# A change to a kernel

A Trainium2 kernel in raw Bass. Each change is traced through the code before it is run; then its result is given, and at the end why.

## The inputs

From the reference program:

~~~python
kernel_name = 'mk_perceiver_d2_seqx_r2_c17fb3'
~~~

The reference program's inputs, by name, type and shape:

~~~text
x: float32 [16, 64, 512]
ctx_1024: float32 [16, 512, 512]
mask_Bx1x1xS2_fk0: float32 [16, 1, 1, 512]
L0_xattn_Wq: float32 [512, 512]
L0_xattn_bq: float32 [512]
L0_xattn_Wk: float32 [512, 512]
L0_xattn_bk: float32 [512]
L0_xattn_Wv: float32 [512, 512]
L0_xattn_bv: float32 [512]
L0_xattn_Wo: float32 [512, 512]
L0_xattn_bo: float32 [512]
L0_attn_key: float32 [4, 512, 512]
L0_attn_value: float32 [4, 512, 512]
L0_attn_time_maa_x: float32 [512]
L0_attn_time_maa_w: float32 [512]
L0_attn_time_maa_k: float32 [512]
L0_attn_time_maa_v: float32 [512]
L0_attn_time_maa_r: float32 [512]
L0_attn_time_maa_w1: float32 [512, 128]
L0_attn_time_maa_w2: float32 [4, 32, 512]
L0_attn_time_decay: float32 [512]
L0_attn_time_decay_w1: float32 [512, 64]
L0_attn_time_decay_w2: float32 [64, 512]
L0_attn_time_faaaa: float32 [8, 64]
L0_attn_W_r: float32 [512, 512]
L0_attn_W_k: float32 [512, 512]
L0_attn_W_v: float32 [512, 512]
L0_attn_W_o: float32 [512, 512]
L0_attn_ln_w: float32 [512]
L0_attn_ln_b: float32 [512]
L0_ffn_w_gate: float32 [1408, 512]
L0_ffn_w_up: float32 [1408, 512]
L0_ffn_w_down: float32 [512, 1408]
L1_attn_q_Wv: float32 [8, 64, 64]
L1_attn_q_Wr: float32 [7, 64, 64]
L1_attn_q_Wl: float32 [7, 64, 64]
L1_attn_q_b: float32 [512]
L1_attn_k_Wv: float32 [8, 64, 64]
L1_attn_k_Wr: float32 [7, 64, 64]
L1_attn_k_Wl: float32 [7, 64, 64]
L1_attn_k_b: float32 [512]
L1_attn_v_Wv: float32 [8, 64, 64]
L1_attn_v_Wr: float32 [7, 64, 64]
L1_attn_v_Wl: float32 [7, 64, 64]
L1_attn_v_b: float32 [512]
L1_attn_o_Wv: float32 [8, 64, 64]
L1_attn_o_Wr: float32 [7, 64, 64]
L1_attn_o_Wl: float32 [7, 64, 64]
L1_attn_o_b: float32 [512]
L1_ffn_w_gate: float32 [2048, 512]
L1_ffn_w_up: float32 [2048, 512]
L1_ffn_w_down: float32 [512, 2048]
~~~

## The kernel

This version passes the check below. Parts that the changes do not touch are left out, as marked.

~~~python
import itertools
import numpy as np
import concourse.bass as bass
from concourse import mybir
F32 = mybir.dt.float32
BF16 = mybir.dt.bfloat16
I32 = mybir.dt.int32
F32R = mybir.dt.float32r
ALU = mybir.AluOpType
ACT = mybir.ActivationFunctionType
AX = mybir.AxisListType
P = 128
B, T, D = 16, 64, 512
# ... lines 14 to 20 left out
KC = KEYS // P
# ... lines 22 to 54 left out
def load_constants(sp, g, d, w):
    x = d.ins['x'].rearrange("b t d -> (b t) d").rearrange("(n p) d -> p n d", p=P)
    for i in range(X_PARTS):
        n = slice(i * (TILES // X_PARTS), (i + 1) * (TILES // X_PARTS))
# ... lines 59 to 82 left out
class Quantiser:
    def __init__(self, nc, tmp):
        self.nc, self.tmp = nc, tmp
    def __call__(self, q, out, src, n):
# ... lines 87 to 90 left out
        if q == 0:
            return v.tensor_reduce(amax, blocks(src), AX.X, ALU.max, apply_absolute_value=True)
# ... lines 93 to 111 left out
class TokenQuantiser:
    def __init__(self, nc):
        self.nc = nc
    def __call__(self, q, t, at, x, large, out, n):
# ... lines 116 to 119 left out
        if q == 0:
            return v.tensor_reduce(amax, blocks(x), AX.X, ALU.max, apply_absolute_value=True)
# ... lines 122 to 131 left out
        if q == 6:
            return v.scalar_tensor_tensor(out, large, LEAST_LARGE, x, ALU.max, ALU.subtract)
# ... lines 134 to 144 left out
WHOLE = 1.5 * 2.0 ** 23
# ... lines 146 to 149 left out
def layernorm(nc, g, tag, out_t, scale=1.0, loads=None, first=False, known=0):
    s = lambda n: g.sems.take(f"{tag}_{n}")
    stats_done, aggr_done, var_eps, std_done, rstd_done = s("stats"), s("aggr"), s("var_eps"), s("std"), s("rstd")
    normed, turned, copied = s("normed"), s("turned"), s("turned_copied")
    rows_of = lambda t: (out_t[:, :, t * P:(t + 1) * P], g.bank[t][:, :].rearrange("p (c n) -> p c n", c=CH))
    with nc.Block() as block:
# ... lines 156 to 160 left out
        def _(dve):
# ... lines 162 to 174 left out
            for t in range(TILES):
                nc.vector.tensor_scalar(g.XN[:, t, :], g.X[:, t, :], g.mean_var[:, t, 0:1], g.rstd[:, 2, t:t + 1],
                                        ALU.subtract, ALU.mult).then_inc(normed, 1)
            for t in VECTOR_TILES:
                dve.wait_ge(turned, t + 1)
# ... lines 180 to 182 left out
        def _(act):
            act.wait_ge(var_eps, 1)
            nc.scalar.activation(g.rstd[:, 1, :], g.rstd[:, 0, :], ACT.Sqrt).then_inc(std_done, 1)
            for t in range(TILES):
                if t not in VECTOR_TILES:
                    act.wait_ge(turned, t + 1)
# ... lines 189 to 191 left out
        def _(pe):
# ... lines 193 to 196 left out
            for t in range(TILES):
# ... lines 198 to 201 left out
                last.then_inc(turned, 1)
# ... lines 203 to 206 left out
def opening(nc, g, d, w):
# ... lines 208 to 218 left out
    with nc.Block() as block:
# ... lines 220 to 223 left out
        def _(pool):
            nc.gpsimd.memset(w.ones[:, :], 1.0).then_inc(w.ones_done, 1)
            for i, (weight, lower) in enumerate(((w.Wk, w.lower_k), (w.Wv, w.lower_v))):
                pool.wait_ge(w.upper_done, i + 1)
                nc.gpsimd.tensor_tensor(lower[:, :, :], weight[:, :, :], w.raw_upper[i], ALU.subtract).then_inc(w.lower_done, 1)
# ... lines 229 to 267 left out
        def _(act):
            for half in range(2):
                tiles = slice(half * HALF_TILES, (half + 1) * HALF_TILES)
# ... lines 271 to 282 left out
        def _(dve):
            def normalise(half):
# ... lines 285 to 296 left out
                for t in range(lo, hi):
                    nc.vector.tensor_scalar(g.XN[:, t, :], g.X[:, t, :], g.mean_var[:, t, 0:1], g.rstd[:, 2, t:t + 1],
                                            ALU.subtract, ALU.mult).then_inc(normed, 1)
# ... lines 300 to 303 left out
            def context_lower(c):
                dve.wait_ge(w.ctxt_ready, c + 1)
                nc.vector.tensor_tensor(w.ctxT_lower[0][:, c, :], w.whole[0][:, c, :], w.ctxT[0][:, c, :].bitcast(F32),
                                        ALU.subtract).then_inc(w.ctx_lower, 1)
# ... lines 308 to 359 left out
def projected_attention(nc, g, d, w):
# ... lines 361 to 372 left out
    heads_done, x_done, bias_added, stats_done = s_("heads_done"), s_("x_done"), s_("bias_added"), s_("stats")
# ... lines 374 to 382 left out
    def emptied(what, b, i):
        if what == "out":
            return x_done, 2 * b + i + 1
# ... lines 386 to 388 left out
    with nc.Block() as block:
        @block.sync
        def _(sp):
# ... lines 392 to 397 left out
            def pieces(it, k):
                part = slice(it * WEIGHT_PIECE, (it + 1) * WEIGHT_PIECE)
# ... lines 400 to 455 left out
        def _(pe):
# ... lines 457 to 461 left out
            def key(b, p):
# ... lines 463 to 469 left out
                cols = slice(p * P, (p + 1) * P)
# ... lines 471 to 476 left out
            def value(b, p):
# ... lines 478 to 480 left out
                cols = slice(p * P, (p + 1) * P)
# ... lines 482 to 487 left out
            def scores(b, half):
                tokens = slice(b * T, (b + 1) * T)
# ... lines 490 to 493 left out
                for e in range(2):
                    for r in range(4):
                        rows = slice(32 * r, 32 * r + 32)
# ... lines 497 to 630 left out
        def _(dve):
# ... lines 632 to 636 left out
            def context_lower(b, c):
# ... lines 638 to 641 left out
                nc.vector.tensor_tensor(w.ctxT_lower[b % 2][:, c, :], w.whole[b % 2][:, c, :],
                                        w.ctxT[b % 2][:, c, :].bitcast(F32), ALU.subtract).then_inc(ctx_lower, 1)
# ... lines 644 to 663 left out
            def add_out(t, j):
                cols = slice(j * 256, (j + 1) * 256)
                bank, full, count = filled("out", t, j)
                if j == 0:
                    dve.wait_ge(bias_added, t + 1)
                dve.wait_ge(full, count)
                nc.vector.tensor_tensor(g.X[:, t, cols], g.X[:, t, cols], bank[:, 0:256], ALU.add).then_inc(x_done, 1)
# ... lines 671 to 679 left out
            def magnitudes(b, s):
# ... lines 681 to 687 left out
                nc.vector.tensor_reduce(w.abs_part[:, i:i + 1], w.abs_piece[:, :], AX.X, ALU.add,
                                        apply_absolute_value=True).then_inc(abs_step, 1)
# ... lines 690 to 692 left out
            def rounding(n):
                part = w.abs_piece[:, :]
                dve.wait_ge(round_loaded, 16 * (n + 1))
                nc.vector.tensor_scalar(part, part, g.inv_mean[:, n % 3:n % 3 + 1], WHOLE, ALU.mult, ALU.add).then_inc(round_step, 1)
                dve.wait_ge(round_step, 2 * n + 1)
                nc.vector.tensor_scalar(part, part, WHOLE - 1, WHOLE + 1, ALU.max, ALU.min).then_inc(round_step, 1)
# ... lines 699 to 701 left out
                nc.vector.tensor_scalar(w.round_out[:, :], part, WHOLE, None, ALU.subtract).then_inc(round_done, 1)
# ... lines 703 to 710 left out
            def moments(t):
                dve.wait_ge(x_done, 2 * t + 2)
# ... lines 713 to 725 left out
            for b in range(LAST):
# ... lines 727 to 745 left out
                if b % 2 == 0 and b > 0:
                    add_out(b // 2 - 1, 0)
# ... lines 748 to 753 left out
                if b % 2 == 0 and b > 0:
                    add_out(b // 2 - 1, 1)
# ... lines 756 to 775 left out
            add_out(TILES - 1, 0)
            add_out(TILES - 1, 1)
# ... lines 778 to 793 left out
def cross_attention(nc, g, d, w, loads, zeros):
# ... lines 795 to 800 left out
    inverted, heads_done, x_done, zeroed = s_("inverted"), s_("heads_done"), s_("x_done"), s_("zeroed")
# ... lines 802 to 806 left out
    last_summed, last_stats, last_aggr, last_eps, last_std, last_rstd, last_normed, last_turned, last_copied = (
        s_(f"last_{n}") for n in ("summed", "stats", "aggr", "eps", "std", "rstd", "normed", "turned", "copied"))
    prob = lambda k, r: w.prob[4 * (k % 2) + r]
    turned = lambda k, r: w.PT[4 * (k % 2) + r]
    with nc.Block() as block:
# ... lines 812 to 825 left out
        def _(pool):
# ... lines 827 to 830 left out
            for t in range(TILES):
                pool.wait_ge(heads_done, 2 * t + 2)
                nc.gpsimd.tensor_tensor(g.X[:, t, :], g.X[:, t, :], w.heads[t % 2][:, :], ALU.add).then_inc(x_done, 1)
        @block.tensor
        def _(pe):
            def scores(k):
# ... lines 837 to 841 left out
                for e in range(2):
                    c = 2 * half + e
                    for r in range(4):
                        rows = slice(32 * r, 32 * r + 32)
# ... lines 846 to 861 left out
            def half_product(k):
# ... lines 863 to 871 left out
                for e in range(2):
                    c = 2 * half + e
                    for kc in range(KC):
                        for r in range(4):
                            h = head_of(half, e, r)
                            last = nc.tensor.matmul(pv[32 * r:32 * r + 32, c * T:(c + 1) * T],
                                                    w.ctx[b % 4][:, kc, h * HD:(h + 1) * HD],
                                                    turned(k, r)[:, kc * P + e * T:kc * P + (e + 1) * T],
# ... lines 880 to 915 left out
        def _(act):
# ... lines 917 to 921 left out
            def turned_copy(k, r):
# ... lines 923 to 925 left out
                nc.scalar.activation(turned(k, r)[:, :], probt[(4 * k + r) % 3][:, :], ACT.Copy).then_inc(scalar_copied, 1)
# ... lines 927 to 954 left out
        def _(dve):
# ... lines 956 to 963 left out
            def turned_copy(k, r):
# ... lines 965 to 967 left out
                nc.vector.tensor_copy(turned(k, r)[:, :], probt[(4 * k + r) % 3][:, :]).then_inc(vector_copied, 1)
            def finish_heads(b):
                t, tokens = b // 2, slice(b % 2 * T, (b % 2 + 1) * T)
# ... lines 971 to 976 left out
                if b % 2 == 0 and t >= 2:
                    dve.wait_ge(x_done, t - 1)
                for e in range(2):
                    rows = slice(e * T, (e + 1) * T)
# ... lines 981 to 985 left out
            def moments(t):
                dve.wait_ge(x_done, t + 1)
# ... lines 988 to 995 left out
            def early_normalise():
# ... lines 997 to 999 left out
                for t in range(EARLY_TILES):
                    nc.vector.tensor_scalar(g.XN[:, t, :], g.X[:, t, :], g.mean_var[:, t, 0:1], g.rstd[:, 2, t:t + 1],
                                            ALU.subtract, ALU.mult).then_inc(normed, 1)
# ... lines 1003 to 1015 left out
            nc.vector.tensor_scalar(g.XN[:, final, :], g.X[:, final, :], g.mean_var[:, final, 0:1], g.rstd[:, 2, final:TILES],
                                    ALU.subtract, ALU.mult).then_inc(last_normed, 1)
# ... lines 1018 to 1034 left out
def time_mix_loads(nc, g, d, w):
# ... lines 1036 to 1038 left out
    def loads(sp):
# ... lines 1040 to 1043 left out
        for i in range(2):
            part = slice(i * DECAY_LORA, (i + 1) * DECAY_LORA)
# ... lines 1046 to 1058 left out
def level_products(nc, w, bank, level, m):
    r = w.XX if level == 0 else w.rT
    for i in range(2):
        for h in range(WHEADS):
            rows = slice(h % 2 * WHD, (h % 2 + 1) * WHD)
            at = (4 * i + h // 2) * T
            for e in range(2):
                tok = slice((2 * m + i) * P + e * T, (2 * m + i) * P + (e + 1) * T)
# ... lines 1067 to 1100 left out
def time_mix(nc, g, w, loads, late_load):
# ... lines 1102 to 1117 left out
    place = lambda j: (j % CH, slice(j // CH * 512, (j // CH + 1) * 512))
# ... lines 1119 to 1122 left out
    with nc.Block() as block:
# ... lines 1124 to 1139 left out
        def _(dve):
# ... lines 1141 to 1153 left out
            def normalise(t):
                nc.vector.tensor_scalar(g.XN[:, t, :], g.X[:, t, :], g.mean_var[:, t, 0:1], g.rstd[:, 2, t:t + 1],
                                        ALU.subtract, ALU.mult).then_inc(normed, 1)
            def shift(j):
# ... lines 1158 to 1161 left out
                nc.vector.tensor_tensor(xx[:, :, 1:T], x[:, :, 0:T - 1], x[:, :, 1:T], ALU.subtract).then_inc(shifted, 1)
# ... lines 1163 to 1176 left out
            def rest_of_weight():
                dve.wait_ge(weight_upper, 1)
                nc.vector.tensor_tensor(w.W_r_lower[:, :, :], w.W_r[:, :, :], w.W_r_upper[:, :, :].bitcast(F32),
                                        ALU.subtract).then_inc(weight_lower, 1)
            def rest_of_key_weight():
                dve.wait_ge(key_weight_upper, 1)
                nc.vector.tensor_tensor(w.W_k_lower[:, :, :], w.W_k[:, :, :], w.W_k_upper[:, :, :].bitcast(F32),
                                        ALU.subtract).then_inc(key_weight_lower, 1)
            def rest_of_key_mix(c):
                dve.wait_ge(k_upper, c + 1)
                nc.vector.tensor_tensor(w.k_lower[:, c, HALF:TOK], w.mixed[1][:, c, HALF:TOK], w.k_upper[c].bitcast(F32),
                                        ALU.subtract).then_inc(k_lower, 1)
            def rest_of_mix(j):
                c, tok = place(j)
                dve.wait_ge(r_upper, j + 1)
                nc.vector.tensor_tensor(w.r_lower[:, c, tok], w.mixed[3][:, c, tok], upper_piece(j).bitcast(F32),
                                        ALU.subtract).then_inc(r_lower, 1)
            def value(t):
# ... lines 1195 to 1197 left out
                nc.vector.tensor_reduce(w.moments[:, 0, t, :], heads(bank[:, :]), AX.X, ALU.add).then_inc(value_summed, 1)
# ... lines 1199 to 1202 left out
                nc.vector.tensor_tensor(heads(g.XN[:, t, :]), heads(bank[:, :]),
                                        w.moments[:, 1, t, :].unsqueeze(2).to_broadcast([P, WHEADS, WHD]),
                                        ALU.subtract).then_inc(values_done, 1)
# ... lines 1206 to 1271 left out
        def _(pe):
# ... lines 1273 to 1290 left out
            def mix(f, j):
# ... lines 1292 to 1294 left out
                rows = slice(f * MIX, (f + 1) * MIX)
# ... lines 1296 to 1301 left out
            def late_key(j):
                c, tok = place(j)
                cols = slice(c * P, (c + 1) * P)
# ... lines 1305 to 1311 left out
            def receptance(j):
                c, tok = place(j)
                cols = slice(c * P, (c + 1) * P)
# ... lines 1315 to 1325 left out
            def low_decay(half):
                tok = slice(half * 512, (half + 1) * 512)
                pe.wait_ge(mix_done[0], 4 * half + 4)
                product(f"low{half}", [(w.decay_w1[:, kc, :], w.mixed[0][:, kc, tok]) for kc in range(CH)])
            def decay(half):
                pe.wait_ge(*emptied(f"low{half}"))
                for c in range(CH):
                    rows = slice(c % 2 * DECAY_LORA, (c % 2 + 1) * DECAY_LORA)
# ... lines 1334 to 1499 left out
def wkv(nc, g, w, loads, tokens_w):
# ... lines 1501 to 1504 left out
    turned, turned_copied, out_full, x_done = s("turned"), s("turned_copied"), s("out_full"), s("x_done")
    stats_done = s("x_stats")
    first_aggr, first_eps, first_std, first_rstd, first_normed, first_step = (
        s(f"first_{n}") for n in ("aggr", "eps", "std", "rstd", "normed", "step"))
    heads = lambda ap: ap.rearrange("p (h n) -> p h n", n=WHD)
    spread = lambda ap: ap.unsqueeze(2).to_broadcast([P, WHEADS, WHD])
    with nc.Block() as block:
# ... lines 1512 to 1516 left out
        def _(pe):
# ... lines 1518 to 1523 left out
            def outputs(t):
                if t >= TILES // 2:
                    pe.wait_ge(level_taken, 4 * (LEVELS - EARLY_LEVELS - 1) + (t - 4) // 2 * 2 + 2)
                for h in range(WHEADS):
                    for e in range(2):
                        rows = slice(e * T, (e + 1) * T)
# ... lines 1530 to 1532 left out
            def turn(t):
# ... lines 1534 to 1536 left out
                last.then_inc(turned, 1)
            def out_product(t):
# ... lines 1539 to 1542 left out
                last.then_inc(out_full, 1)
# ... lines 1544 to 1567 left out
        def _(act):
# ... lines 1569 to 1574 left out
            def turned_copy(t):
                act.wait_ge(turned, t + 1)
# ... lines 1577 to 1601 left out
        def _(dve):
# ... lines 1603 to 1611 left out
            def variance(t):
                dve.wait_ge(squared, t + 1)
                nc.vector.tensor_reduce(w.moments[:, 0, t, :], heads(w.AT[:, t, :]), AX.X, ALU.add).then_inc(var_done, 1)
# ... lines 1615 to 1623 left out
            def add_out(t):
                dve.wait_ge(out_full, t + 1)
                nc.vector.tensor_tensor(g.X[:, t, :], g.X[:, t, :], g.bank[t][:, :], ALU.add).then_inc(x_done, 1)
            def moments(t):
                dve.wait_ge(x_done, t + 1)
# ... lines 1629 to 1636 left out
            def first_normalise():
# ... lines 1638 to 1640 left out
                nc.vector.tensor_scalar(tokens_w.xq[:, :], g.X[:, 0, :], g.mean_var[:, 0, 0:1], g.rstd[:, 2, 0:1],
                                        ALU.subtract, ALU.mult).then_inc(first_normed, 1)
# ... lines 1643 to 1648 left out
            behind = {2: [(normalise, 0), (variance, 2), (normalise, 1)],
                      3: [(variance, 3), (normalise, 2)], 4: [(normalise, 3), (add_out, 0)], 5: [(add_out, 1)],
                      6: [(add_out, 2), (first_variance, 0)]}
# ... lines 1652 to 1661 left out
            for t in range(4, TILES + 5):
# ... lines 1663 to 1666 left out
                if t == 5:
                    add_out(3)
# ... lines 1669 to 1676 left out
                if t >= 9:
                    add_out(t - 5)
# ... lines 1679 to 1693 left out
def fp4_layer(nc, g, w, late_loads):
# ... lines 1695 to 1698 left out
    gate_up_full, silu_done, hidden_done = s("gate_up_full"), s("silu_done"), s("hidden_done")
    h_upper, h_lower, down_upper, down_lower = s("h_upper"), s("h_lower"), s("down_upper"), s("down_lower")
    xq_sized, h_sized = s("xq_sized"), s("h_sized")
    step, turn_full, out_full, x_done = s("step"), s("turn_full"), s("out_full"), s("x_done")
    stats_done, aggr_done, var_eps, std_done, rstd_done = (s(f"ln_{n}") for n in ("stats", "aggr", "var_eps", "std", "rstd"))
    head_aggr, head_eps, head_std, head_rstd, head_normed, rows_turned, rows_copied = (
        s(f"head_{n}") for n in ("aggr", "eps", "std", "rstd", "normed", "turned", "copied"))
    R = len(N0)
    gate, up, work = g.bank[0:3], g.bank[3:6], g.bank[6:8]
    LAST_OUT, HEAD_BANKS = work[0], up + gate + [work[1]]
# ... lines 1709 to 1721 left out
    hidden_bank = lambda t, r: gate[r] if t == LAST else (gate[0], up[0], gate[1])[r]
    with nc.Block() as block:
# ... lines 1724 to 1728 left out
        def _(pool):
            pool.wait_ge(rstd_done, 1)
            for t in range(2, TILES):
                pool.wait_ge(xq_full, t)
                nc.gpsimd.tensor_scalar(w.xq[:, :], g.X[:, t, :], g.mean_var[:, t, 0:1], g.rstd[:, 2, t:t + 1],
                                        ALU.subtract, ALU.mult).then_inc(xq_ready, 1)
        @block.tensor
        def _(pe):
# ... lines 1737 to 1773 left out
            def three_products(t, bank, upper, lower, r, kc):
                at, n = N0[r]
                cols = slice(at, at + n)
# ... lines 1777 to 1788 left out
            def first_up():
                pe.wait_ge(up_lower, IC0)
                n = 0
                for r in range(R):
                    for kc in range(CH):
                        last = three_products(0, up[r], w.up_upper, w.up_lower, r, kc)
# ... lines 1795 to 1802 left out
            def gate_up(t):
# ... lines 1804 to 1806 left out
                for r in range(R):
                    pe.wait_ge(hidden_done, (t - 1) * R + r + 1)
                    for bank, upper, lower in ((gate[r], w.gate_upper, w.gate_lower), (up[r], w.up_upper, w.up_lower)):
# ... lines 1810 to 1812 left out
            def turn_hidden(t):
                pe.wait_ge(step, (t + 1) * TOKEN_STEPS)
                for r, (at, n) in enumerate(N0):
                    pe.wait_ge(hidden_done, (t + 1) * R + (1, 1, 2)[r])
# ... lines 1817 to 1819 left out
                    ins.then_inc(turn_full, 1)
# ... lines 1821 to 1830 left out
            def out_product(t):
                if t > 0:
                    pe.wait_ge(x_done, t)
# ... lines 1834 to 1837 left out
                lower_products(work[1]).then_inc(out_full, 1)
            def last_tile():
                pe.wait_ge(h_lower, LAST * R)
                for r, (at, n) in enumerate(N0):
                    pe.wait_ge(step, LAST * TOKEN_STEPS + PIECE_DONE[r])
# ... lines 1843 to 1845 left out
                    ins.then_inc(turn_full, 1)
# ... lines 1847 to 1849 left out
                lower_products(LAST_OUT).then_inc(out_full, 1)
                pe.wait_ge(x_done, LAST)
# ... lines 1852 to 1871 left out
        def _(act):
# ... lines 1873 to 1883 left out
            def silu(t, r):
                at, n = N0[r]
                act.wait_ge(gate_up_full, t * R + r + 1)
                if t > 0:
                    act.wait_ge(hidden_done, (t - 1) * R + r + 1)
                else:
                    act.wait_ge(down_turned, DOWNS)
                nc.scalar.activation(w.silu[:, at:at + n], gate[r][:, 0:n], ACT.Silu).then_inc(silu_done, 1)
            def upper_hidden(t, r):
                act.wait_ge(turn_full, t * R + r + 1)
                if r == 0 and t > 0:
                    act.wait_ge(out_full, t)
# ... lines 1896 to 1899 left out
            def hidden_sizes(at, n, scaled):
                act.wait_ge(step, scaled)
# ... lines 1902 to 1918 left out
            for r in range(R):
                silu(0, r)
            for t in range(LAST):
# ... lines 1922 to 1924 left out
                for r in range(R):
                    silu(t + 1, r)
# ... lines 1927 to 1941 left out
        def _(dve):
            quantise = TokenQuantiser(nc)
            def gate_rest(r):
                dve.wait_ge(gate_upper, r + 1)
                cols = slice(r * P, (r + 1) * P)
                nc.vector.tensor_tensor(w.gate_lower[:, :, cols], chunks(gate_turn_bank(r)[:, :]),
                                        w.gate_upper[:, :, cols].bitcast(F32), ALU.subtract).then_inc(gate_lower, 1)
            def up_rest(r):
# ... lines 1950 to 1952 left out
                cols = slice(r * P, (r + 1) * P)
                nc.vector.tensor_tensor(w.up_lower[:, :, cols], chunks(up_turn_bank(r)[:, :]),
                                        w.up_upper[:, :, cols].bitcast(F32), ALU.subtract).then_inc(up_lower, 1)
            def down_rest(n):
# ... lines 1957 to 1960 left out
                nc.vector.tensor_tensor(w.down_lower[:, at // P:(at + width) // P, r * P:(r + 1) * P],
                                        chunks(down_turn_bank(n)[:, 0:width]), down_upper_block(r, at, width).bitcast(F32),
                                        ALU.subtract).then_inc(down_lower, 1)
            def lower_tokens(t):
                dve.wait_ge(x_upper, t + 1)
                nc.vector.tensor_tensor(w.x_lower[t % 2][:, :, :], work[0][:, :].rearrange("p (c n) -> p c n", c=CH),
                                        w.x_upper[t % 2][:, :, :].bitcast(F32), ALU.subtract).then_inc(x_lower, 1)
# ... lines 1968 to 1974 left out
            def second_tile():
# ... lines 1976 to 1979 left out
                nc.vector.tensor_scalar(w.xq[:, :], g.X[:, 1, :], g.mean_var[:, 1, 0:1], g.rstd[:, 2, 1:2],
                                        ALU.subtract, ALU.mult).then_inc(xq_ready, 1)
# ... lines 1982 to 1992 left out
            def product(t, r):
                at, n = N0[r]
                if t > 0:
                    dve.wait_ge(step, t * TOKEN_STEPS)
                dve.wait_ge(silu_done, t * R + r + 1)
                nc.vector.tensor_tensor(w.h[:, at:at + n], w.silu[:, at:at + n], up[r][:, 0:n], ALU.mult).then_inc(hidden_done, 1)
            def scale_hidden(at, n, base):
                for q in range(SCALED):
                    if base + q > 0:
                        dve.wait_ge(step, base + q)
                    quantise(q, w.hidden_scales, at, w.h[:, at:at + n], w.hq[:, at:at + n], w.hq[:, at:at + n], n).then_inc(step, 1)
            def round_hidden(at, n, base, sized):
                dve.wait_ge(h_sized, sized)
                for q in range(SCALED, TOKEN_STEPS):
                    dve.wait_ge(step, base + q - SCALED)
                    quantise(q, w.hidden_scales, at, w.h[:, at:at + n], w.hq[:, at:at + n], w.hq[:, at:at + n], n).then_inc(step, 1)
            def scale_tile(t):
                dve.wait_ge(hidden_done, t * R + R)
                if t > 0:
                    dve.wait_ge(turn_full, t * R)
# ... lines 2013 to 2015 left out
            def scale_piece(r):
                at, n = N0[r]
                dve.wait_ge(hidden_done, LAST * R + r + 1)
                if r == 0:
                    dve.wait_ge(turn_full, LAST * R)
# ... lines 2021 to 2024 left out
            def lower_hidden(t, r):
                at, n = N0[r]
                dve.wait_ge(h_upper, t * R + r + 1)
                nc.vector.tensor_tensor(w.h_lower[:, at:at + n], hidden_bank(t, r)[:, 0:n], hidden_part(r).bitcast(F32),
                                        ALU.subtract).then_inc(h_lower, 1)
            def add_out(t):
                dve.wait_ge(out_full, t + 1)
                nc.vector.tensor_tensor(g.X[:, t, :], g.X[:, t, :], work[1][:, :], ALU.add).then_inc(x_done, 1)
                dve.wait_ge(x_done, t + 1)
                nc.vector.bn_stats(g.stats[:, t, :], g.X[:, t, :]).then_inc(stats_done, 1)
            def head_normalise():
# ... lines 2036 to 2044 left out
                for t in range(HEAD_TILES):
                    nc.vector.tensor_scalar(w.head[:, t, :], g.X[:, t, :], g.mean_var[:, t, 0:1], g.rstd[:, 2, t:t + 1],
                                            ALU.subtract, ALU.mult).then_inc(head_normed, 1)
# ... lines 2048 to 2064 left out
            for t in range(LAST):
# ... lines 2066 to 2071 left out
                if t > 0:
                    add_out(t - 1)
# ... lines 2074 to 2084 left out
            add_out(LAST - 1)
# ... lines 2086 to 2095 left out
def band_window(kc):
    lo, hi = max(kc * P - 64, 0), min(kc * P + 192, D)
    return slice(lo, hi), slice(lo - kc * P + 64, hi - kc * P + 64)
# ... lines 2099 to 2117 left out
def sparse_stage(nc, g, w, loads, tokens_w):
# ... lines 2119 to 2125 left out
    out_full, x_done, moments_done, value_copied = s("out_full"), s("x_done"), s("moments"), s("value_copied")
    known_aggr, known_eps, known_std, known_rstd, known_normed, early_normed, early_amax, early_steps, early_scaled, early_rounded = (
        s(f"token_{n}") for n in ("aggr", "eps", "std", "rstd", "pool_normed", "normed", "amax", "steps", "scaled", "rounded"))
    tokens = lambda j: slice(j // CH * 512, (j // CH + 1) * 512)
    LATE = range(EARLY_TILES, TILES)
    late = slice(EARLY_TILES, TILES)
# ... lines 2132 to 2137 left out
    with nc.Block() as block:
# ... lines 2139 to 2142 left out
        def _(pool):
            def subtract_max(v):
                pool.wait_ge(max_done, v + 1)
                nc.gpsimd.tensor_tensor(blocks(prob(v)[:, :]), blocks(prob(v)[:, :]), spread(w.rowmax[v % 4][:, :]),
                                        ALU.subtract).then_inc(shifted, 1)
# ... lines 2148 to 2161 left out
            for t in range(EARLY, KNOWN):
                nc.gpsimd.tensor_scalar(g.XN[:, t, :], g.X[:, t, :], g.mean_var[:, t, 0:1], g.rstd[:, 2, t:t + 1],
                                        ALU.subtract, ALU.mult).then_inc(known_normed, 1)
        @block.tensor
        def _(pe):
# ... lines 2167 to 2185 left out
            def scores(group):
# ... lines 2187 to 2190 left out
                for half in range(2):
                    for b in range(4):
                        at, tok = b * P + half * T, slice((4 * group + b) * T, (4 * group + b + 1) * T)
                        for e in range(2):
                            for r in range(4):
                                rows = slice(32 * r, 32 * r + 32)
# ... lines 2197 to 2209 left out
            def products(pair):
# ... lines 2211 to 2214 left out
                for e in range(2):
                    for b in range(4):
                        for half in range(2):
                            for r in (first, first + 1):
                                rows = slice(half * T, (half + 1) * T)
# ... lines 2220 to 2223 left out
            def out_product(t):
                group = t // 2
                pe.wait_ge(heads_ready, 2 * group + 2)
                if t > 0:
                    pe.wait_ge(x_done, t)
                tok = slice(t % 2 * P, (t % 2 + 1) * P)
# ... lines 2230 to 2233 left out
                last.then_inc(out_full, 1)
# ... lines 2235 to 2313 left out
        def _(dve):
            def add_out(t):
                dve.wait_ge(out_full, t + 1)
                dve.wait_ge(bias_added, t + 1)
                nc.vector.tensor_tensor(g.X[:, t, :], g.X[:, t, :], out[:, :], ALU.add).then_inc(x_done, 1)
                if t > 0:
                    dve.wait_ge(x_done, t)
                    nc.vector.bn_stats(g.stats[:, t - 1, :], g.X[:, t - 1, :]).then_inc(moments_done, 1)
            def front(v):
# ... lines 2323 to 2328 left out
                nc.vector.tensor_reduce(w.rowmax[v % 4][:, :], blocks(prob(v)[:, :]), AX.X, ALU.max).then_inc(max_done, 1)
# ... lines 2330 to 2335 left out
            def early_normalise():
# ... lines 2337 to 2339 left out
                for t in range(EARLY):
                    nc.vector.tensor_scalar(g.XN[:, t, :], g.X[:, t, :], g.mean_var[:, t, 0:1], g.rstd[:, 2, t:t + 1],
                                            ALU.subtract, ALU.mult).then_inc(early_normed, 1)
            def early_maxima():
                for t in range(EARLY):
                    dve.wait_ge(early_normed, t + 1)
                    nc.vector.tensor_reduce(tokens_w.amax[:, t:t + 1], g.XN[:, t, :], AX.X, ALU.max,
                                            apply_absolute_value=True).then_inc(early_amax, 1)
                dve.wait_ge(early_amax, EARLY)
                token_steps(nc, dve, g, tokens_w, 0, EARLY, early_steps, 0)
            def early_round():
# ... lines 2351 to 2354 left out
                for t in range(EARLY):
                    dve.wait_ge(early_scaled, t + 1)
                    nc.vector.tensor_scalar(tokens_w.x16[:, t, :], g.XN[:, t, :], WHOLE, WHOLE, ALU.add,
                                            ALU.subtract).then_inc(early_rounded, 1)
            def sums(v):
                dve.wait_ge(exp_done, v + 1)
                nc.vector.tensor_reduce(w.rowsum[(v + 2) % 4][:, :], blocks(prob(v)[:, :]), AX.X, ALU.add).then_inc(sum_done, 1)
# ... lines 2362 to 2378 left out
            for t in LATE:
                nc.vector.tensor_scalar(g.XN[:, t, :], g.X[:, t, :], g.mean_var[:, t, 0:1], g.rstd[:, 2, t:t + 1],
                                        ALU.subtract, ALU.mult).then_inc(normed, 1)
# ... lines 2382 to 2393 left out
            for v in range(4, UNITS + STEPS_MORE):
# ... lines 2395 to 2398 left out
                if v >= 9 and v % 2 == 1:
                    add_out((v - 9) // 2)
# ... lines 2401 to 2407 left out
R1 = INTER1 // 512
IC1 = INTER1 // P
def ternary_loads(g, d, w):
    def loads(sp):
        for i, to in enumerate((w.gateT, w.upT, w.downT)):
            sp.dma_start(to[:, :, :].rearrange("p c n -> p (c n)"), d.ternary[i]).then_inc(g.ternary_loaded[i], 16)
    return loads
EARLY = 2
KNOWN = 4
def token_steps(nc, dve, g, w, lo, hi, done, base):
    nc.vector.tensor_scalar(w.xstep[:, lo:hi], w.amax[:, lo:hi], 1e-5, 1.0 / 127.0, ALU.max, ALU.mult).then_inc(done, 1)
    dve.wait_ge(done, base + 1)
    nc.vector.reciprocal(w.xinv[:, lo:hi], w.xstep[:, lo:hi]).then_inc(done, 1)
    for i in range(2):
        nc.vector.tensor_scalar(w.worth[:, i, lo:hi], w.xstep[:, lo:hi], g.mean[:, i:i + 1], None, ALU.mult).then_inc(done, 1)
def ternary_layer(nc, g, w, out):
    s = lambda n: g.sems.take(f"ffn1_{n}")
    stats_done, aggr_done, var_eps, std_done, rstd_done = s("ln_stats"), s("ln_aggr"), s("ln_var_eps"), s("ln_std"), s("ln_rstd")
    pool_normed, amax_done, steps_done = s("pool_normed"), s("amax"), s("steps")
    pool_scaled, pool_rounded = s("pool_scaled"), s("pool_rounded")
    x_turned, x_copied = s("x_turned"), s("x_copied")
# ... lines 2429 to 2435 stand in the diff
    def x_turn_bank(t):
        return (x_bank, out_bank)[t] if t < EARLY else x_bank
    with nc.Block() as block:
        @block.sync
        def _(sp):
            rows = out.rearrange("b t d -> (b t) d").rearrange("(n p) d -> p n d", p=P)
            for t in range(TILES):
                sp.wait_ge(x_done, t + 1)
                sp.dma_start(rows[:, t, :], g.X[:, t, :]).then_inc(g.out_stored, 16)
            sp.wait_ge(g.out_stored, 16 * TILES)
        @block.gpsimd
        def _(pool):
            def whole_tokens(t):
                nc.gpsimd.tensor_scalar(g.XN[:, t, :], g.XN[:, t, :], w.xinv[:, t:t + 1], 127.0, ALU.mult,
                                        ALU.min).then_inc(pool_scaled, 1)
                pool.wait_ge(pool_scaled, t - EARLY + 1)
                nc.gpsimd.tensor_scalar(w.x16[:, t, :], g.XN[:, t, :], WHOLE, WHOLE, ALU.add, ALU.subtract).then_inc(pool_rounded, 1)
            pool.wait_ge(steps_done, STEPS)
            for t in range(EARLY, KNOWN):
                whole_tokens(t)
            pool.wait_ge(rstd_done, 1)
            for t in range(KNOWN, TILES):
                nc.gpsimd.tensor_scalar(g.XN[:, t, :], g.X[:, t, :], g.mean_var[:, t, 0:1], g.rstd[:, 2, t:t + 1],
                                        ALU.subtract, ALU.mult).then_inc(pool_normed, 1)
# ... lines 2460 to 2463 left out
        def _(pe):
# ... lines 2465 to 2472 left out
            def gate_up(t, r):
                if r == 0:
                    pe.wait_ge(x_copied, t + 1)
                if t == r == 0:
                    for i in range(2):
                        pe.wait_ge(g.ternary_loaded[i], 16)
                if t * R1 + r >= 2:
                    pe.wait_ge(hidden_done, t * R1 + r - 1)
                for bank, weight in ((gate[r % 2], w.gateT), (up[r % 2], w.upT)):
                    for kc in range(CH):
                        last = nc.tensor.matmul(bank[:, :], w.x16T[:, kc, t * P:(t + 1) * P], weight[:, kc, r * 512:(r + 1) * 512],
                                                start=kc == 0, stop=kc == CH - 1)
                last.then_inc(gate_up_full, 1)
            def turn_hidden(t):
                for i in range(2):
                    pe.wait_ge(h_ready, 2 * t + i + 1)
                    if t > 0:
                        pe.wait_ge(turned, 2 * t + i - 1)
                    for c in range(8):
                        last = nc.tensor.transpose(work[i][:, :].bitcast(BF16)[:, c * P:(c + 1) * P],
                                                   w.h16[:, (8 * i + c) * P:(8 * i + c + 1) * P], g.ident16[:, :])
                    last.then_inc(turn_full, 1)
            def out_product(t):
# ... lines 2496 to 2502 stand in the diff
                    last = nc.tensor.matmul(out_bank[:, :], w.hT[:, kc * P:(kc + 1) * P], w.downT[:, kc, :],
                                            start=kc == 0, stop=kc == IC1 - 1)
                last.then_inc(out_full, 1)
            for t in range(EARLY):
                turn_tokens(t)
            for r in range(R1):
                gate_up(0, r)
            for t in range(TILES):
                for r in range(R1):
                    if t < LAST:
                        gate_up(t + 1, r)
                    if r == 2:
                        turn_hidden(t)
                if t + EARLY < TILES:
                    turn_tokens(t + EARLY)
                out_product(t)
        @block.scalar
        def _(act):
            def copy_tokens(t):
                act.wait_ge(x_turned, t + 1)
# ... lines 2523 to 2525 left out
            def silu(t, r):
                act.wait_ge(gate_up_full, t * R1 + r + 1)
                if r == 0 and t >= EARLY:
                    act.wait_ge(steps_done, STEPS if t < KNOWN else 2 * STEPS)
                if t > 0:
                    act.wait_ge(hidden_done, t * R1 + r + 1 - R1)
                nc.scalar.activation(w.silu[:, r * 512:(r + 1) * 512], gate[r % 2][:, :], ACT.Silu,
                                     scale=w.worth[:, 0, t:t + 1]).then_inc(silu_done, 1)
            def copy_hidden(t):
                for i in range(2):
                    act.wait_ge(turn_full, 2 * t + i + 1)
                    if i == 0 and t > 0:
                        act.wait_ge(out_full, t)
                    nc.scalar.activation(w.hT[:, i * 1024:(i + 1) * 1024], work[i][:, :].bitcast(BF16),
                                         ACT.Copy).then_inc(turned, 1)
# ... lines 2541 to 2544 left out
            for r in range(R1):
                silu(0, r)
            for t in range(TILES):
                for r in range(R1):
                    if t < LAST:
                        silu(t + 1, r)
# ... lines 2551 to 2553 left out
                    copy_tokens(t + EARLY)
        @block.vector
        def _(dve):
            def moments():
                nc.vector.bn_stats(g.stats[:, LAST, :], g.X[:, LAST, :]).then_inc(stats_done, 1)
                for t in range(KNOWN, TILES):
                    if t == LAST:
                        dve.wait_ge(stats_done, 1)
                    nc.vector.bn_aggr(g.mean_var[:, t, :], g.stats[:, t, :]).then_inc(aggr_done, 1)
                dve.wait_ge(aggr_done, TILES - KNOWN)
                nc.vector.tensor_scalar(g.rstd[:, 0, KNOWN:TILES], g.mean_var[:, KNOWN:TILES, 1], LN_EPS, None,
                                        ALU.add).then_inc(var_eps, 1)
            def deviations():
                dve.wait_ge(std_done, 1)
                nc.vector.reciprocal(g.rstd[:, 2, KNOWN:TILES], g.rstd[:, 1, KNOWN:TILES]).then_inc(rstd_done, 1)
            def more_steps(k):
                lo, hi = ((EARLY, KNOWN), (KNOWN, TILES))[k]
                for t in range(lo, hi):
                    if k == 1:
                        dve.wait_ge(pool_normed, t - KNOWN + 1)
                    nc.vector.tensor_reduce(w.amax[:, t:t + 1], g.XN[:, t, :], AX.X, ALU.max,
# ... lines 2575 to 2593 stand in the diff
                nc.vector.tensor_scalar(w.hmax[:, 1:2], w.hmax[:, 0:1], 1e-5, 1.0 / 127.0, ALU.max, ALU.mult).then_inc(hstep_done, 1)
# ... lines 2595 to 2624 stand in the diff
    d = Group()
    d.ins, d.ident, d.wkv_masks, d.diagonal, d.sparse = (ins, ins["ident"], ins["wkv_masks"], ins["diagonal"],
                                                         ins["sparse"])
    d.fp4 = [nc.dram_tensor(f"fp4_weight{i}", (P, WEIGHT_ROW), F32, kind="Internal").ap() for i in range(3)]
    d.ternary = [nc.dram_tensor(f"ternary_weight{i}", (P, TERNARY_ROW), BF16, kind="Internal").ap() for i in range(3)]
    d.ctxT = ins["turned_context"]
    d.mask = nc.dram_tensor("mask_scratch", (B, KEYS), F32, kind="Internal").ap()
    a = Arena(nc, SBUF_START, SBUF_END)
    g = Group()
    g.arena, g.sems = a, Semaphores(nc)
    g.out_stored = nc.alloc_semaphore("out_stored")
    g.band_zeroed = nc.alloc_semaphore("band_zeroed")
    g.band_loaded, g.value_rows_loaded = nc.alloc_semaphore("band_loaded"), nc.alloc_semaphore("value_rows_loaded")
    g.ternary_loaded = [nc.alloc_semaphore(f"ternary_loaded{i}") for i in range(3)]
    g.ctx_loaded = [nc.alloc_semaphore(f"l1x_ctx_loaded{i}") for i in range(4)]
    g.keys_loaded = [nc.alloc_semaphore(f"l1x_keys_loaded{i}") for i in range(3)]
    g.fp4_loaded = [nc.alloc_semaphore(f"fp4_loaded{i}") for i in range(3)]
    g.X = a("X", [P, TILES, D], F32)
    g.XN = a("XN", [P, TILES, D], F32)
    g.XNT = a("XNT", [P, CH, TOK], F32)
# ... lines 2645 to 2710 left out
        after = a.top
# ... lines 2712 to 2748 left out
    def fp4_buffers():
# ... lines 2750 to 2754 left out
        turned = [P, CH, INTER0]
        w.gate_upper, w.up_upper = (a.over(f"f0_{n}_upper", turned, F32R, below) for n, below in (("gate", "tm_XX"), ("up", "tm_mixed2")))
        w.gate_lower = a.over("f0_gate_lower", turned, F32R, "tm_Wk", size)
        assert a.at["tm_Wk"] + 2 * size <= a.end
        w.up_lower = a.over("f0_up_lower", turned, F32R, "tm_mixed0", 2 * CH * TOK * 4 - size)
# ... lines 2760 to 2764 left out
        w.silu, w.h, w.hq = (a.over(f"f0_{n}", [P, INTER0], F32, "tm_kT", size + i * INTER0 * 4)
                             for i, n in enumerate(("silu", "h", "hq")))
# ... lines 2767 to 2784 left out
        assert a.top <= g.band_start
        a.top = g.band_start
        w.sparse = a("sp_sparse", [P, T], F32)
        w.band = a("sp_band", [P, 4, CH, 4 * 64], F32)
        a.top = stage_start
        w.QT, w.kT = (a(f"sp_{n}", [P, CH, TOK], F32) for n in ("QT", "kT"))
        w.VB = a("sp_VB", [P, B, D // 2], F32)
        w.prob = [a(f"sp_prob{i}", [P, PAIRS * T], F32) for i in range(6)]
        w.PT = [a(f"sp_PT{i}", [P, PAIRS * T], F32) for i in range(4)]
        w.rowmax, w.rowsum, w.rinv = ([a(f"sp_{n}{i}", [P, PAIRS], F32) for i in range(4)] for n in ("rowmax", "rowsum", "rinv"))
        w.headsT = [a(f"sp_headsT{i}", [P, CH, 4 * T], F32) for i in range(2)]
        assert a.top <= g.band_start
        return w
    def ternary_buffers():
        w = Group()
        weights_start = g.band_start - 3 * INTER1 * CH * 2
        assert a.top <= weights_start
        a.top = weights_start
        w.gateT, w.upT = (a(f"f1_{n}", [P, CH, INTER1], BF16, 2) for n in ("gateT", "upT"))
        w.downT = a("f1_downT", [P, IC1, D], BF16, 2)
# ... lines 2805 to 2811 stand in the diff
        w.out_worth = a("f1_out_worth", [P, 2], F32)
        assert a.top <= weights_start
        w.x16 = a.over("f1_x16", [P, TILES, D], BF16, "XNT")
        w.x16T = a.over("f1_x16T", [P, CH, TOK], BF16, "XNT", TILES * D * 2)
        return w
    w = projected_attention_buffers()
    opening(nc, g, d, w)
    projected_attention(nc, g, d, w)
    g.sems.give_back()
    a.top = stage_start
    w = time_mix_buffers()
    time_mix(nc, g, w, *time_mix_loads(nc, g, d, w))
    next_w = fp4_buffers()
    wkv(nc, g, w, fp4_loads(g, d, next_w), next_w)
    g.sems.give_back()
    w = next_w
    a.top = stage_start
    next_w = attention_buffers()
    fp4_layer(nc, g, w, first_contexts(d, next_w))
    g.sems.give_back()
# ... lines 2832 to 2842 left out
def shape_constants():
# ... lines 2844 to 2849 left out
    step = 8
    while step < T:
        keep |= dist == step
        step *= 2
# ... lines 2854 to 2861 left out
def kernel(**inputs):
# ... lines 2863 to 2873 left out
    turned = np.ascontiguousarray(np.asarray(inputs["ctx_1024"]).reshape(B, P, KC, CH, P).transpose(0, 4, 3, 2, 1))
    arrays["in_turned_context"] = turned.reshape(B, P, CH, KEYS)
# ... lines 2876 to 2880 left out
~~~

## The check

Each version is built for the chip and then run in the instruction-level simulator with its race detector on. The run must end, and the outputs must be finite and agree with the reference within bounds. A version can fail by a data race, a semaphore race, a deadlock, NaN or inf, wrong values, a read of memory that it has not written, or a refusal by the build. The simulator fills memory that was never written with NaN and refuses most reads of bytes that still belong to an earlier tile.

## Change 1, to the kernel above

~~~diff
--- before.py
+++ after.py
@@ -2429,7 +2429,7 @@
     gate_up_full, silu_done, hidden_done = s("gate_up_full"), s("silu_done"), s("hidden_done")
     hmax_done, hstep_done, hinv_done, worth_done, h_scaled, h_ready = (s("hmax"), s("hstep"), s("hinv"), s("hworth"),
                                                                        s("h_scaled"), s("h_ready"))
-    turn_full, turned, out_full, x_scaled, x_done = s("turn_full"), s("turned"), s("out_full"), s("x_scaled"), s("x_done")
+    turn_full, turned, out_full, x_done = s("turn_full"), s("turned"), s("out_full"), s("x_done")
     gate, up, work, out_bank, x_bank = g.bank[0:2], g.bank[2:4], g.bank[4:6], g.bank[6], g.bank[7]
     LAST = TILES - 1
     STEPS = 4
@@ -2496,7 +2496,7 @@
                 if t == 0:
                     pe.wait_ge(g.ternary_loaded[2], 16)
                 else:
-                    pe.wait_ge(x_scaled, t)
+                    pe.wait_ge(x_done, t)
                 for kc in range(IC1):
                     if kc % 8 == 0:
                         pe.wait_ge(turned, 2 * t + kc // 8 + 1)
@@ -2575,19 +2575,16 @@
                                             apply_absolute_value=True).then_inc(amax_done, 1)
                 dve.wait_ge(amax_done, hi - EARLY)
                 token_steps(nc, dve, g, w, lo, hi, steps_done, STEPS * k)
-            def hidden(t):
-                if t > 0:
-                    dve.wait_ge(h_ready, 2 * t)
-                for r in range(R1):
-                    dve.wait_ge(silu_done, t * R1 + r + 1)
-                    n = slice(r * 512, (r + 1) * 512)
-                    nc.vector.scalar_tensor_tensor(w.h[:, n], up[r % 2][:, :], w.worth[:, 1, t:t + 1], w.silu[:, n], ALU.mult,
-                                                   ALU.mult).then_inc(hidden_done, 1)
-                    if r == 0 and t >= 2:
-                        add_out(t - 2)
-                    dve.wait_ge(hidden_done, t * R1 + r + 1)
-                    nc.vector.tensor_reduce(w.hmax4[:, r:r + 1], w.h[:, n], AX.X, ALU.max,
-                                            apply_absolute_value=True).then_inc(hmax_done, 1)
+            def multiply(t, r):
+                dve.wait_ge(silu_done, t * R1 + r + 1)
+                n = slice(r * 512, (r + 1) * 512)
+                nc.vector.scalar_tensor_tensor(w.h[:, n], up[r % 2][:, :], w.worth[:, 1, t:t + 1], w.silu[:, n], ALU.mult,
+                                               ALU.mult).then_inc(hidden_done, 1)
+            def maximum(t, r):
+                dve.wait_ge(hidden_done, t * R1 + r + 1)
+                nc.vector.tensor_reduce(w.hmax4[:, r:r + 1], w.h[:, r * 512:(r + 1) * 512], AX.X, ALU.max,
+                                        apply_absolute_value=True).then_inc(hmax_done, 1)
+            def step(t):
                 dve.wait_ge(hmax_done, R1 * t + R1)
                 nc.vector.tensor_reduce(w.hmax[:, 0:1], w.hmax4[:, :], AX.X, ALU.max).then_inc(hstep_done, 1)
                 dve.wait_ge(hstep_done, 2 * t + 1)
@@ -2595,30 +2592,48 @@
                 dve.wait_ge(hstep_done, 2 * t + 2)
                 nc.vector.reciprocal(w.hmax[:, 2:3], w.hmax[:, 1:2]).then_inc(hinv_done, 1)
                 dve.wait_ge(hinv_done, t + 1)
-                for i in range(2):
-                    n = slice(i * 1024, (i + 1) * 1024)
-                    nc.vector.tensor_scalar(w.h[:, n], w.h[:, n], w.hmax[:, 2:3], 127.0, ALU.mult, ALU.min).then_inc(h_scaled, 1)
-                    dve.wait_ge(h_scaled, 2 * t + i + 1)
-                    if t > 0:
-                        dve.wait_ge(turn_full, 2 * t + i - 1)
-                    nc.vector.tensor_scalar(w.h16[:, n], w.h[:, n], WHOLE, WHOLE, ALU.add, ALU.subtract).then_inc(h_ready, 1)
+            def round_half(t, i):
+                n = slice(i * 1024, (i + 1) * 1024)
+                nc.vector.tensor_scalar(w.h[:, n], w.h[:, n], w.hmax[:, 2:3], 127.0, ALU.mult, ALU.min).then_inc(h_scaled, 1)
+                dve.wait_ge(h_scaled, 2 * t + i + 1)
+                if t > 0:
+                    dve.wait_ge(turn_full, 2 * t + i - 1)
+                nc.vector.tensor_scalar(w.h16[:, n], w.h[:, n], WHOLE, WHOLE, ALU.add, ALU.subtract).then_inc(h_ready, 1)
+            def worth_of_out(t):
                 nc.vector.tensor_scalar(w.out_worth[:, t % 2:t % 2 + 1], w.hmax[:, 1:2], g.mean[:, 2:3], None,
                                         ALU.mult).then_inc(worth_done, 1)
             def add_out(t):
                 dve.wait_ge(out_full, t + 1)
                 dve.wait_ge(worth_done, t + 1)
-                if t > 0:
-                    dve.wait_ge(x_done, t)
-                nc.vector.tensor_scalar(w.y[:, :], out_bank[:, :], w.out_worth[:, t % 2:t % 2 + 1], None, ALU.mult).then_inc(x_scaled, 1)
-                dve.wait_ge(x_scaled, t + 1)
-                nc.vector.tensor_tensor(g.X[:, t, :], g.X[:, t, :], w.y[:, :], ALU.add).then_inc(x_done, 1)
+                nc.vector.scalar_tensor_tensor(g.X[:, t, :], out_bank[:, :], w.out_worth[:, t % 2:t % 2 + 1], g.X[:, t, :],
+                                               ALU.mult, ALU.add).then_inc(x_done, 1)
             moments()
             more_steps(0)
             deviations()
             for t in range(TILES):
-                hidden(t)
-                if t == 1:
-                    more_steps(1)
+                for r in range(R1):
+                    if t > 2 or r > 1 or t == 0:
+                        if t > 0 and r == (0 if t > 2 else 2):
+                            dve.wait_ge(h_ready, 2 * t)
+                        multiply(t, r)
+                        if r == 0 and t >= 2:
+                            add_out(t - 2)
+                        maximum(t, r)
+                    if t == 2 and r == 1:
+                        more_steps(1)
+                step(t)
+                round_half(t, 0)
+                if t < 2:
+                    dve.wait_ge(h_ready, 2 * t + 1)
+                    multiply(t + 1, 0)
+                    multiply(t + 1, 1)
+                round_half(t, 1)
+                worth_of_out(t)
+                if t < 2:
+                    if t == 1:
+                        add_out(0)
+                    maximum(t + 1, 0)
+                    maximum(t + 1, 1)
             add_out(LAST - 1)
             add_out(LAST)
 def build(nc, ins, out):
@@ -2805,7 +2820,6 @@
         a.top = stage_start
         w.silu, w.h = (a(f"f1_{n}", [P, INTER1], F32) for n in ("silu", "h"))
         w.h16, w.hT = (a(f"f1_{n}", [P, INTER1], BF16, 2) for n in ("h16", "hT"))
-        w.y = a("f1_y", [P, D], F32)
         w.amax, w.xstep, w.xinv = (a(f"f1_{n}", [P, TILES], F32) for n in ("amax", "xstep", "xinv"))
         w.worth = a("f1_worth", [P, 2, TILES], F32)
         w.hmax, w.hmax4 = a("f1_hmax", [P, 4], F32), a("f1_hmax4", [P, 4], F32)
~~~

### Trace

1. Hunks, in order.
- Semaphore list: `x_scaled` is dropped.
- `out_product`, t > 0: waits `x_done >= t` in place of `x_scaled >= t`, before writing `out_bank`.
- `hidden(t)` is split into `multiply`, `maximum` and `step`. These touch `up[r % 2]`, `w.silu`, `w.h`, `w.hmax4`, `w.hmax`.
- The rounding loop becomes `round_half(t, i)` and `worth_of_out(t)`. These touch `w.h`, `w.h16`, `w.out_worth`.
- `add_out`: two instructions through `w.y` become one `scalar_tensor_tensor` writing `g.X[:, t, :]`.
- The main Vector loop is reordered for t = 0, 1, 2, and `more_steps(1)` moves.
- `w.y` (2048 bytes per partition) leaves the arena, so `amax`, `xstep`, `xinv`, `worth`, `hmax`, `hmax4` and `out_worth` move down.

2. Vector order by hand, with R1 = 2048 / 512 = 4.
- t=0: multiply/maximum (0,0) to (0,3); step(0); round(0,0); wait `h_ready >= 1`; multiply (1,0), (1,1); round(0,1); worth(0); maximum (1,0), (1,1).
- t=1: r = 0, 1 skipped; at r=2 wait `h_ready >= 2`; multiply/maximum (1,2), (1,3); step(1); round(1,0); wait `h_ready >= 3`; multiply (2,0), (2,1); round(1,1); worth(1); add_out(0); maximum (2,0), (2,1).
- t=2: r = 0, 1 skipped; more_steps(1); wait `h_ready >= 4`; multiply/maximum (2,2), (2,3); step, both halves, worth(2).
- t=3: wait `h_ready >= 6`; multiply (3,0); add_out(1); maximum (3,0); and so on. t=7 runs add_out(5), then 6 and 7 follow.
Every (t,r) is multiplied once and in ascending order, so `hidden_done` keeps its meaning. `hmax_done` reaches 4t+4 before each step. add_out runs 0 to 7 once each; t=2 does not repeat 0, since its r=0 body is skipped.

3. Is `w.h` overwritten too early? multiply (1,0) and (1,1) write columns 0:1024. Their last reader is the second instruction of round(0,0), which increments `h_ready` to 1, and the wait for 1 precedes them. round(0,1) touches only 1024:2048. Those columns are rewritten by multiply (1,2) after `h_ready >= 2`. At t=1 the values are 3 and 4; for t=3 the wait is 6 before r=0. The maxima of tile 0 have finished because step(0) waited `hmax_done >= 4`. No overlap remains.

4. Can the early maxima spoil `hmax4` or `hmax`? maximum (1,0) writes `hmax4[:, 0:1]` after step(0) waited `hstep_done >= 1`, set by the reduce that read `hmax4`. Its own input is covered by `hidden_done >= 5`. `hmax[:, 2:3]` is rewritten in step(1), after both scalings of tile 0 were waited through `h_scaled`. `hmax[:, 1:2]` is also read by worth(0). The later maxima (1,0) to (1,3) stand behind that read on the same queue, and step(1) waits for them with `hmax_done >= 8`. The Trainium skill calls VectorE's queue strict FIFO and says a next op starts once the pipeline has emptied unless it is not held; the rewrite is several waited instructions behind the read.

5. Does putting multiply(t+1, 0..1) ahead of round_half(t,1) close a cycle? For t=0 it needs `silu_done` 5 and 6.
- PE has gate_up(1,0) and gate_up(1,1) before turn_hidden(0). They wait `hidden_done >= 3` and 4, met by tile 0.
- silu(1,0) waits `hidden_done >= 1`.
- gate_up(1,2) needs `hidden_done >= 5`, from multiply(1,0); gate_up(1,3) needs 6.
- turn_hidden(0) needs `h_ready` 1 and 2, and round(0,1) waits nothing from the PE at t=0.
For t=1, gate_up(2,0) stands behind out_product(0) on PE. That needs `turned` 1 and 2 from copies of tile 0's turned halves, and no add_out. Its `hidden_done` needs for (2,0) and (2,1) are 7 and 8, both met. round(1,1) needs `turn_full >= 2`, from turn_hidden(0). The exact place of `copy_hidden` on ScalarE is left out, but copy_hidden(0) needs `turn_full` 1 and 2 only, and the next-tile SiLUs that can precede it, (1,0) to (1,3), need gate_up values already traced and `hidden_done` at most 4. No cycle appears.

6. Do add_out and out_product deadlock through the new `x_done` wait? add_out(0) waits `out_full >= 1`; out_product(0) has no `x_done` wait. out_product(1) waits 1, given at t=1. out_product(2) waits 2, given by add_out(1) after multiply(3,0). gate_up(3,0) stands after out_product(1) and before out_product(2), so that multiply is reachable. At the end, out_product(6) waits 6 from add_out(5) at t=7, and out_product(7) waits 7 from add_out(6). All advance.

7. Is the moved `more_steps(1)` reachable and early enough? It waits for `pool_normed` 1 to 4. The pool needs `rstd_done` and `steps_done >= 4`, both issued before the loop. `silu(4, 0)` needs `steps_done >= 8`, and multiply(4,0) waits for that SiLU; more_steps(1) runs at t=2. Tile 2's `worth` comes from more_steps(0), and silu(2,0) waits `steps_done >= 4`, so multiply(2,0) inherits it.

8. Is the fused instruction legal and ordered? One tensor input is PSUM (`out_bank`), the other SBUF, with a [P,1] SBUF scalar. The Trainium skill allows at most one PSUM tensor input and does not count pointer scalars. All start at partition 0. Output equals in1 element for element, computing out*worth + X as before. `x_done` fires at completion, after the bank read, so PE's next write is ordered. The store waits `x_done >= t + 1`. The removed self-wait protected `w.y`, which is gone.

9. Is `out_worth` still two-deep? worth(2) rewrites slot 0 after add_out(0) at t=1; worth(3) rewrites slot 1 after add_out(1) at t=3; later tiles behave like t=3. Each add_out waits `worth_done >= t + 1`. X[:, 0] is now written before more_steps(1), but this stage's pool reads only X[:, 4:8], and the last-tile statistics read X[:, 7].

10. Does the arena shift hurt? `sparse_stage` writes `tokens_w.amax`, `xstep`, `xinv`, `worth` while its own buffers live. `silu`, `h`, `h16`, `hT` take 8192+8192+4096+4096 = 24576 bytes, so `amax` moves from offset 26624 to 24576. With CH = 4 and TOK = 1024, QT is 16384 bytes, so `amax` now falls at byte 8192 of `kT`: chunk 2, token 0. Before it was chunk 2, token 512. The four buffers are 32+32+32+64 = 160 bytes, about 40 tokens, all in group 0.

11. Does anything still read those `kT` tokens then? They belong to group 0's scores, `(4 * group + b) * T`. `early_maxima` needs `early_normed` of tiles 0 and 1, whose final values follow `add_out` and hence `out_full`. out_product(0) waits for group 0's heads, which follow group 0's scores. Some waits in `early_normalise` are left out, but the new address is read by an earlier group than the old one. This closes in the safer direction.

12. No fault is found. The riskiest new access is multiply(t+1,0) into the half just rounded, closed by `dve.wait_ge(h_ready, 2 * t + 1)`; next is the shifted `amax` over `kT`, closed by group 0's scores preceding out_product(0). Forecast: the version should build, finish and agree with the reference.

Verdict before the run: it passes the check (chance of passing: 90 in 100).

### Result

The version passed the check.

## Why change 1 passed

A near version failed with a data race:

~~~text
RaceCondition: Single-core race (core 0)
WRITE(f1_h_15089) without proper synchronization with prior op READ(f1_h_15089) which is DVE instruction #1947, but this WRITE is only synchronized with DVE instructions through #1946.
Prior Instruction I-17313 : DVE TensorScalarPtr wait:S[ffn1_h_scaled]>=2 out=[dt.bfloat16@f1_h16_15090_set+1024:[[2048, 128], [1, 1024]]] in=[dt.float32@f1_h_15089_set+1024:[[2048, 128], [1, 1024]], 12582912, 12582912] op0=AluOpType.add reverse0=False op1=AluOpType.subtract reverse1=False apply_transpose=False is_tensor_scalar_addr=False is_scalar_tensor_tensor=False is_tensor_tensor_scan=False negate_second_output=False  update:S[ffn1_h_ready]++1
[cut]
~~~

From that version to this one:

~~~diff
--- before.py
+++ after.py
@@ -2614,5 +2614,5 @@
                 for r in range(R1):
                     if t > 2 or r > 1 or t == 0:
-                        if r == 0 and t > 0:
+                        if t > 0 and r == (0 if t > 2 else 2):
                             dve.wait_ge(h_ready, 2 * t)
                         multiply(t, r)
@@ -2821,5 +2821,4 @@
         w.silu, w.h = (a(f"f1_{n}", [P, INTER1], F32) for n in ("silu", "h"))
         w.h16, w.hT = (a(f"f1_{n}", [P, INTER1], BF16, 2) for n in ("h16", "hT"))
-        w.y = a("f1_y", [P, D], F32)
         w.amax, w.xstep, w.xinv = (a(f"f1_{n}", [P, TILES], F32) for n in ("amax", "xstep", "xinv"))
         w.worth = a("f1_worth", [P, 2, TILES], F32)
~~~

The easiest place to break is `w.h[:, 1024:1536]`. The second instruction of `round_half(0, 1)` reads columns 1024 to 2047, and `multiply(1, 2)` soon overwrites the first 512 of them on the same engine. Tile 1's r = 0 and r = 1 are peeled off into tile 0's tail, so the loop body first runs at r = 2. This version puts the wait there: `r == (0 if t > 2 else 2)` gives `h_ready >= 2` before `multiply(1, 2)`, and 4 before `multiply(2, 2)`.

The near version tested `r == 0 and t > 0` inside a branch that skips r = 0 for t = 1 and 2, so those tiles never reached that wait. Its message names as prior read the instruction that waits `ffn1_h_scaled >= 2`, reads `f1_h` from element 1024 and increments `ffn1_h_ready`: the rounding of `round_half(0, 1)`. The writer is cut off, but is likely `multiply(1, 2)`. The later maxima wait only for `hidden_done` 5 and 6, set by multiplies issued before that read; the scaling just ahead of it is covered by the `h_scaled` wait, which fits "through #1946".

The rule, from the message: a later Vector write needs a wait reaching the earlier Vector read, or an explicit drain; queue order is not enough for the detector. The removal of `w.y` plays no part in that race.

On a chip. No chip run of this version is shown, and a pass in the simulator leaves that open.

The trace in hindsight. The forecast was right. Step 3 decided it: "Those columns are rewritten by multiply (1,2) after `h_ready >= 2`" is exactly the wait whose absence broke the near version. Step 12 ranked the other half, `multiply(t+1, 0)`, as riskiest; that access is also closed, by `2 * t + 1`, but it is not the one that raced.



The passing run settles for the checker the doubts on deadlock in steps 5 and 6 and on the shifted arena in steps 10 and 11. Step 5 rested partly on the unseen place of `copy_hidden`. Step 11 rested on left-out lines of `scores` and `early_normalise`.

To carry over. When loop trips are peeled forward into the previous tile's tail, check that a wait guarded by the first trip's index still runs, and that it precedes the first remaining write into the buffer that the earlier tile was still reading.
